# A change to a kernel

A Trainium2 kernel in raw Bass. Each change is traced through the code before it is run; then its result is given, and at the end why.

## The inputs

From the reference program:

~~~python
kernel_name = 'mk_adj_preln_d4_adj_256_01d9a2'
~~~

The reference program's inputs, by name, type and shape:

~~~text
x: float32 [4096, 256]
adj: int32 [4096, 4096]
L0_gnn_W: float32 [256, 256]
L0_gnn_a_src: float32 [256, 1]
L0_gnn_a_dst: float32 [256, 1]
L0_gnn_W_bcdt: float32 [256, 384]
L0_gnn_b_bcdt: float32 [384]
L0_gnn_abp_w: float32 [128, 256]
L0_gnn_abp_b: float32 [256]
L0_gnn_cp_w: float32 [128, 1]
L0_gnn_cp_b: float32 [1]
L0_gnn_W_hz: float32 [256, 1024]
L0_gnn_b_hz: float32 [1024]
L0_gnn_out_w: float32 [512, 256]
L0_gnn_out_b: float32 [256]
L0_gnn_fe1_w: float32 [256, 512]
L0_gnn_fe1_b: float32 [512]
L0_gnn_fe_ln_g: float32 [512]
L0_gnn_fe_ln_b: float32 [512]
L0_gnn_fe2_w: float32 [512, 256]
L0_gnn_fe2_b: float32 [256]
L0_gnn_A: float32 [128]
L0_gnn_D: float32 [1]
L0_gnn_g1_w: float32 [512, 512]
L0_gnn_g1_b: float32 [512]
L0_gnn_g_ln_g: float32 [512]
L0_gnn_g_ln_b: float32 [512]
L0_gnn_g2_w: float32 [512, 256]
L0_gnn_g2_b: float32 [256]
L0_gnn_ln_g: float32 [256]
L0_gnn_ln_b: float32 [256]
L1_gnn_W: float32 [256, 256]
L1_gnn_b: float32 [256]
L2_gnn_W: float32 [256, 256]
L2_gnn_a: float32 [512, 1]
L3_gnn_Wq: float32 [256, 256]
L3_gnn_Wk: float32 [256, 256]
L3_gnn_Wv: float32 [256, 256]
~~~

## The kernel

This version passes the check below. Parts that the changes do not touch are left out, as marked.

~~~python
import math
from contextlib import ExitStack
import concourse.bass as bass
from concourse import mybir
F32 = mybir.dt.float32
F16 = mybir.dt.float16
BF16 = mybir.dt.bfloat16
U8 = mybir.dt.uint8
I32 = mybir.dt.int32
# ... lines 10 to 16 stand in the diff
D = 256
T = N // P
R = 4
G = T // R
GW = R * P
K = D // P
S = 128
H = 512
HK = H // P
VW = D + 2
WF = D + 3
EPS = 1e-5
PSCALE = 16384.0
# ... lines 30 to 32 left out
class Steps:
    def __init__(self, sem):
        self.sem, self.base = sem, START
    def plan(self, *stages):
        self.first, self.per, self.made = {}, 0, 0
        for name, n in stages:
            self.first[name] = self.per
            self.per += n
    def at(self, rnd, stage, i=0):
        return self.base + rnd * self.per + (self.first[stage] + i + 1)
    def before(self, rnd, stage, i=0, back=1):
        assert self.base >= back * self.per
        return self.at(rnd - back, stage, i)
    def one(self, stage, i=0):
        assert self.first[stage] + i == self.made % self.per, (stage, i, self.made % self.per)
        self.made += 1
        return 1
    def close(self, rounds):
        assert self.made % self.per == 0 and self.made
        self.base += rounds * self.per
class Count:
    def __init__(self, sem):
        self.sem = sem
    def upto(self, i):
        return i + 1
# ... lines 58 to 64 stand in the diff
        at = 0
        for name, k, n in group:
            where[name] = (pack, at, k, n)
            at += k * n
        sizes.append(at)
    bias, at = {}, 0
    for name, n in [("bcdt", 2 * S), ("fe1", H), ("fe2", D), ("out", D), ("g1", H), ("g2", D), ("W1", D)]:
# ... lines 72 to 74 left out
def build(nc, a, out):
    where, sizes, bias_at, bias_n = layout()
    top = ExitStack()
# ... lines 78 to 83 left out
    def sb(stack, name, shape, dt):
        n = sum(x.split(".")[0] == name for x in named)
        named.add(f"{name}.{n}")
        return stack.enter_context(nc.sbuf_tensor(f"{name}_{n}" if n else name, shape, dt))
    def sem(name):
        return top.enter_context(nc.semaphore(name))
    with top:
        psum = top.enter_context(nc.psum_tensor("bank", [P, 8, 512], F32))
# ... lines 92 to 99 stand in the diff
        s_out = sem("out_stored")
        s_pass = [sem("dve_passed"), sem("pool_passed"), sem("pe_passed"), sem("sp_passed")]
        ident = sb(top, "ident", [P, P], F32)
        ident8 = sb(top, "ident8", [P, P], U8)
        ones = sb(top, "ones", [P, P], F32)
        ones16 = sb(top, "ones16", [P, P], F16)
        bias3 = sb(top, "bias3", [P, bias_n + bias_n % 2], F16)
# ... lines 107 to 113 stand in the diff
        dmax = sb(top, "dmax", [P, 2], F32)
        VA = sb(top, "VA", [P, 2 * T * VW], F16)
        VB = sb(top, "VB", [P, 2 * T * VW], F16)
        def value(t):
            return t[:, :]
        def rows_of(t):
            return t[:, 0:2 * T * D].bitcast(F32)
        packs = []
        BZ, BH, BABP, FEG, FEB, GG, GB = 0, 4, 8, 10, 14, 18, 22
# ... lines 123 to 127 left out
        def products(pe, out_ap, pairs, bias=None):
            todo = []
            for (sh, sl), (mh, ml) in pairs:
                todo += [(sh, mh), (sh, ml), (sl, mh)]
            if bias is not None:
                at, n = bias_at[bias]
                todo.append((ones16[:, :], bias3[:, at:at + n]))
# ... lines 135 to 144 stand in the diff
            return t[:, r * n:(r + 1) * n]
        def cols(t, k, r):
            return t[0][:, k, r * P:(r + 1) * P], t[1][:, k, r * P:(r + 1) * P]
        def transposes(pe, dst, src, ready=None):
            for r in range(R):
                if ready is not None:
                    pe.wait_ge(*ready(r))
                last = nc.tensor.transpose(dst[:, r * P:(r + 1) * P], src(r), ident[:, :])
            return last
        def v_own(V, part, t, n=D + 1):
            at = (t // R) * (2 * R * VW) + part * (R * VW) + (t % R) * VW
# ... lines 156 to 163 stand in the diff
        packs += [w_dense, w_gate]
        sdc = sb(front, "sdc", [P, T, 3], F32)
        c1 = sb(front, "c1", [P, T], F32)
        gam = sb(front, "gam", [P, T], F32)
# ... lines 168 to 170 left out
        wh = rows_of(VB)
# ... lines 172 to 176 left out
        def counts(*names):
            return [Count(stream_sem(n)) for n in names]
# ... lines 179 to 183 left out
        def early_counts(*names):
            return [Count(early_sem(n)) for n in names]
# ... lines 186 to 189 left out
        def opening():
            NB = bias_n // P
            with ExitStack() as mem, nc.Block() as block:
                first = [sb(mem, f"w_first_{p}", [P, K * WF], F16) for p in ("hi", "lo")]
# ... lines 194 to 197 left out
                hT = [[sb(mem, f"hT_{i}_{p}", [P, K, GW], F16) for p in ("hi", "lo")] for i in range(2)]
# ... lines 199 to 211 left out
                part = [sb(mem, f"part_{i}", [NB, P], F16) for i in range(3)]
# ... lines 213 to 289 left out
                def _(pool):
# ... lines 291 to 298 left out
                    nc.gpsimd.affine_select(out=ident[:, :], in_=ident[:, :], compare_op=ALU.not_equal, fill=1.0,
                                            base=0, pattern=[[-1, P]], channel_multiplier=1).then_inc(made.sem, 1)
# ... lines 301 to 353 left out
                def _(dve):
# ... lines 355 to 407 left out
                    for k in range(K):
                        for j in range(2):
                            nc.vector.tensor_tensor_reduce(
                                out=junk[:, n, :], in0=first32[:, k, 0:D], in1=vecs[:, (1 - j) * D:(2 - j) * D],
                                scale=1.0, scalar=0.0, op0=ALU.mult, op1=ALU.add,
                                accum_out=first32[:, k, D + j:D + j + 1]).then_inc(folded.sem, 1)
# ... lines 414 to 475 left out
        def first_layer():
            Q = T // R
# ... lines 478 to 483 left out
            V = value(VA)
            with ExitStack() as mem, nc.Block() as block:
# ... lines 486 to 491 left out
                whT = [sb(mem, f"whT_{p}", [P, K, GW], F16) for p in ("hi", "lo")]
                hsT = [sb(mem, f"hsT_{p}", [P, K, GW], F16) for p in ("hi", "lo")]
# ... lines 494 to 496 left out
                sT = [sb(mem, f"sT_{p}", [P, HK, 2 * P], F16) for p in ("hi", "lo")]
                feT = [sb(mem, f"feT_{p}", [P, HK, 2 * P], F16) for p in ("hi", "lo")]
                cT = [sb(mem, f"cT_{p}", [P, 2 * K, GW], F16) for p in ("hi", "lo")]
# ... lines 500 to 504 left out
                ag = sb(mem, "ag", [P, R * D], F32)
                rden = sb(mem, "rden", [P, R], F32)
                dtil = sb(mem, "dtil", [P, T], F32)
                red = sb(mem, "red", [P, 1], F32)
# ... lines 509 to 643 left out
                def _(act):
# ... lines 645 to 651 left out
                    def gam_row(g):
                        act.wait_ge(gam_spread.sem, gam_spread.upto(g))
                        if g >= 2:
                            act.wait_ge(weighed.sem, weighed.upto((g - 1) * T - 1))
                        nc.scalar.copy(gamr[:, g % 2, :], bank[AB + 1][:, :]).then_inc(gam_rowed.sem, 1)
# ... lines 657 to 715 left out
                    def fe_silu(d, j):
# ... lines 717 to 724 left out
                        for k in range(HK):
                            last = nc.scalar.activation(F[:, k * 2 * P:(k + 1) * 2 * P], chunk(b, k), ACT.Silu,
                                                        bias=col_b[:, FEB + k:FEB + k + 1],
                                                        scale=col_b[:, FEG + k:FEG + k + 1])
# ... lines 729 to 773 left out
                    def sT_high(f, j):
# ... lines 775 to 777 left out
                        nc.scalar.copy(flat(sT[0][:, :, :]), TH[:, :]).then_inc(sT_hi.sem, 1)
                    def gate_tanh(f, j):
# ... lines 780 to 782 left out
                        nc.scalar.activation(half(TH, j), bank[b][:, :], ACT.Tanh, scale=0.5).then_inc(tanhed.sem, 1)
                    def next_h(z):
# ... lines 785 to 788 left out
                        for r in range(R):
                            last = nc.scalar.activation(row(ag, r), row(xg, r), ACT.Relu, bias=xnb[:, r:r + 1],
                                                        scale=xrs[:, r:r + 1])
                        last.then_inc(h_made.sem, 1)
                    def V_high(z):
                        act.wait_ge(h_made.sem, h_made.upto(z))
                        act.wait_ge(whT_made.sem, whT_made.upto(min(z + 2, G - 1)))
                        act.wait_ge(v_lo.sem, v_lo.upto(T - 1))
                        nc.scalar.copy(own_rows(z, 0)[:, :, 0:D], four_rows(ag)).then_inc(V_hi.sem, 1)
                    act.wait_ge(s_col, 16 * col_loads)
                    act.wait_ge(dtiled.sem, dtiled.upto(0))
                    nc.scalar.activation(omega[:, :], dtil[:, :], ACT.Exp, scale=1.0 - SL).then_inc(omega_x.sem, 1)
                    act.wait_ge(lifted.sem, lifted.upto(0))
# ... lines 802 to 808 stand in the diff
                        for hq in range(HQ):
                            for u in (i * T + 2 * hq, i * T + 2 * hq + 1):
                                if i < G:
# ... lines 812 to 814 left out
                            if i == 0 and hq in (4, 6, 8):
                                if hq == 4:
                                    act.wait_ge(s_gate, 16 * 3)
                                nc.scalar.copy(gate_piece(0, hq // 2 - 2), gate32[hq // 2 - 2]).then_inc(gate_hi.sem, 1)
# ... lines 819 to 885 left out
                def _(dve):
# ... lines 887 to 1058 left out
                    def make_dl(f):
# ... lines 1060 to 1062 left out
                        nc.vector.tensor_tensor(hsr[:, :], ag[:, :], hsr[:, :], ALU.subtract).then_inc(dl_made.sem, 1)
# ... lines 1064 to 1075 left out
                    nc.vector.tensor_reduce(red[:, :], sdc[:, :, 0], AX_X, ALU.max).then_inc(reded.sem, 1)
                    nc.vector.tensor_scalar(c1[:, :], sdc[:, :, 2], kc[:, 0:1], None, ALU.add).then_inc(c1_made.sem, 1)
                    dve.wait_ge(d_spread.sem, d_spread.upto(0))
                    nc.vector.tensor_reduce(dmax[:, 0:1], bank[AB][:, 0:P], AX_X, ALU.max).then_inc(dmaxed.sem, 1)
                    dve.wait_ge(dmaxed.sem, dmaxed.upto(0))
                    nc.vector.tensor_scalar(dtil[:, :], sdc[:, :, 0], dmax[:, 0:1], None, ALU.subtract
                                            ).then_inc(dtiled.sem, 1)
                    nc.vector.tensor_scalar(gam[:, :], sdc[:, :, 1], dmax[:, 0:1], 0.0, ALU.add, ALU.max
                                            ).then_inc(lifted.sem, 1)
                    dve.wait_ge(gam_x.sem, gam_x.upto(0))
                    nc.vector.tensor_scalar(gam[:, :], gam[:, :], PSCALE, None, ALU.mult).then_inc(gam_s.sem, 1)
# ... lines 1087 to 1093 stand in the diff
                    for i in range(G + 2):
                        d, f, z = i, i - 1, i - 2
                        for hq in range(HQ):
                            u = i * T + 2 * hq
# ... lines 1098 to 1100 left out
                            if u >= 2 and u - 1 < G * T:
# ... lines 1102 to 1106 left out
                            if i == 0 and hq in (5, 7, 9):
                                dve.wait_ge(gate_hi.sem, gate_hi.upto(hq // 2 - 2))
                                nc.vector.tensor_tensor(gate_piece(1, hq // 2 - 2), gate32[hq // 2 - 2],
                                                        gate_piece(0, hq // 2 - 2), ALU.subtract).then_inc(gate_lo.sem, 1)
# ... lines 1111 to 1195 left out
                def _(pe):
# ... lines 1197 to 1213 left out
                    def gam_rows(g):
                        for r in range(R):
                            last = nc.tensor.matmul(bank[AB + 1][:, r * P:(r + 1) * P],
                                                    gam[:, g * R + r:g * R + r + 1].broadcast_to([P, P]), ident[:, :],
                                                    start=True, stop=True)
                        last.then_inc(gam_spread.sem, 1)
# ... lines 1220 to 1417 left out
        front.close()
        early.close()
        w_later = [sb(top, f"w_later_{p}", [P, sizes[2]], F16) for p in ("hi", "lo")]
# ... lines 1421 to 1428 stand in the diff
                dve.wait_ge(*ready_all)
                dve.sem_inc(s_pass[0], 1)
            for r, (src, ready) in enumerate(srcs):
                if ready is not None:
                    dve.wait_ge(*ready)
                nc.vector.bn_stats(st[:, r, :], src).then_inc(dve_s.sem, dve_s.one(names[0], r))
            dve.wait_ge(dve_s.sem, dve_s.at(g, names[0], R - 1))
            dve.sem_inc(s_pass[0], 1)
            for r in range(R):
                nc.vector.bn_aggr(mv[:, r, :], st[:, r, :]).then_inc(dve_s.sem, dve_s.one(names[1], r))
            dve.wait_ge(dve_s.sem, dve_s.at(g, names[1], R - 1))
            nc.vector.tensor_scalar(ve[:, :], mv[:, :, 1], EPS, None, ALU.add
                                    ).then_inc(dve_s.sem, dve_s.one(names[2]))
        def inverse_root(pool, g, rstd, ve, var, stage):
            pool.wait_ge(dve_s.sem, dve_s.at(g, var))
            nc.gpsimd.tensor_tensor(rstd[:, :], ve[:, :], nhalf[:, 0:R], ALU.pow
                                    ).then_inc(pool_s.sem, pool_s.one(stage))
        def shift(dve, g, nb, mv, rstd, stage, rstage):
            dve.wait_ge(pool_s.sem, pool_s.at(g, rstage))
            nc.vector.scalar_tensor_tensor(out=nb[:, :], in0=mv[:, :, 0], scalar=-1.0, in1=rstd[:, :],
                                           op0=ALU.mult, op1=ALU.mult).then_inc(dve_s.sem, dve_s.one(stage))
# ... lines 1450 to 1454 left out
        Q = T // R
        def aggregate(V, side, slope=None, wh=None, sums_first=False):
            weighted = slope is not None
            v_at = v_row if weighted else v_own
            with ExitStack() as mem, nc.Block() as block:
                mask = sb(mem, "mask", [P, MS, R * GW], U8)
                ph = sb(mem, "ph", [P, 2 * R, GW], F16)
                ag = sb(mem, "ag", [P, R * D], F32)
                rden = sb(mem, "rden", [P, R], F32)
# ... lines 1464 to 1487 stand in the diff
                def groups(eng, quad, part, make=None, between=None):
                    for q in range(Q):
                        if make is not None:
                            make(q)
                        quad(0, q)
                    if between is not None:
                        between()
                    with eng.Fori(1, G) as g:
                        for q in range(Q):
                            quad(g, q)
                            part(eng, g - 1, q)
                    for q in range(Q):
                        part(eng, G - 1, q)
                @block.sync
                def _(sp):
                    def quad(g, q):
                        eng, stage = (dve_q, "p32") if weighted else (act_q, "hi")
                        sp.wait_ge(eng.sem, eng.before(g * Q + q, stage, R - 1, MS))
                        sp.sem_inc(s_pass[3], 1)
                        sp.dma_start(mask[:, q % MS, :], mask_d[ds(g * P, P), q * (R * GW):(q + 1) * (R * GW)]
                                     ).then_inc(s_mask[q % MS], 16)
# ... lines 1509 to 1517 stand in the diff
                    with pool.Fori(0, G) as g:
                        work["pool"](pool, g)
                    work["end"](pool)
                @block.scalar
                def _(act):
                    def quad(g, q):
                        if not weighted:
                            act.wait_ge(*mask_here(g, q))
                        for r in range(R):
                            if weighted:
                                act.wait_ge(dve_q.sem, dve_q.at(g * Q + q, "p32", r))
                            act.wait_ge(pe_q.sem, pe_q.before(g * Q + q, "pv", r, 2))
# ... lines 1530 to 1549 stand in the diff
                            for r in range(R):
                                act.wait_ge(dve_s.sem, dve_s.at(g, "rden", r))
                                nc.scalar.mul(row(ag, r), bank[r][:, 0:D], rden[:, r:r + 1]
# ... lines 1553 to 1564 stand in the diff
                    def quad(g, q):
                        if not weighted:
# ... lines 1567 to 1572 stand in the diff
                                out=p32[:, r, :], in0=s_row[:, ds(g * GW, GW)],
                                scalar=omega[:, q * R + r:q * R + r + 1],
                                in1=mask[:, q % MS, r * GW:(r + 1) * GW], op0=ALU.max, op1=ALU.mult
                                ).then_inc(dve_q.sem, dve_q.one("p32", r))
                        if q == 0 and not isinstance(g, int) and sums_first:
                            denominators(g - 1)
                        for r in range(R):
                            dve.wait_ge(act_q.sem, act_q.at(n, "hi", r))
# ... lines 1581 to 1598 stand in the diff
                        for r in range(R):
                            nc.vector.reciprocal(rden[:, r:r + 1], bank[r][:, D:D + 1]
                                                 ).then_inc(dve_s.sem, dve_s.one("rden", r))
                    def part(dve, g, q):
                        if q == 0 and (not sums_first or isinstance(g, int)):
# ... lines 1604 to 1618 stand in the diff
                        n = g * Q + q
                        for r in range(R):
# ... lines 1621 to 1627 stand in the diff
                            t = q * R + r
                            for i in range(R):
                                if first:
                                    pe.wait_ge(act_s.sem, act_s.before(g, "ag", i))
# ... lines 1632 to 1634 left out
                                nc.tensor.matmul(acc, p_hi, v_at(V, 0, t), start=first, stop=False)
                                last = nc.tensor.matmul(acc, p_hi, v_at(V, 1, t), start=False,
                                                        stop=final and not weighted)
                                if weighted:
# ... lines 1639 to 1654 stand in the diff
            return nc.scalar.copy(dst, src).then_inc(act_s.sem, act_s.one(stage, i))
        def normal(act, g, h, x, nb, rs, stage="h"):
            act.wait_ge(dve_s.sem, dve_s.at(g, "nb"))
            for r in range(R):
                nc.scalar.activation(row(h, r), row(x, r), ACT.Relu, bias=nb[:, r:r + 1], scale=rs[:, r:r + 1]
                                     ).then_inc(act_s.sem, act_s.one(stage, r))
        def finish_layer1(mem, ag):
            xg = sb(mem, "xg3", [P, R * D], F32)
            xo = sb(mem, "xo1", [P, R * D], F32)
            aT = [sb(mem, f"aT_{p}", [P, K, GW], F16) for p in ("hi", "lo")]
            h = sb(mem, "h1", [P, R * D], F32)
# ... lines 1666 to 1675 stand in the diff
            wh = rows_of(VA)
            later32 = sb(mem, "later32", [P, sizes[2]], F32)
            vecs = sb(mem, "vecs2", [P, 2 * D], F32)
            junk = sb(mem, "junk2", [P, 2 * K, D], F32)
# ... lines 1680 to 1689 stand in the diff
                return later32[:, at:at + k * n].rearrange("p (k n) -> p k n", k=k)
            def sync_make(q):
                if q == 0:
                    sources = [(later(name)[:, :, 0:D], a[src].rearrange("(k p) n -> p k n", p=P)) for name, src in
                               (("W2", "L2_gnn_W"), ("W1", "L1_gnn_WT"), ("Wv", "L3_gnn_Wv"))]
# ... lines 1695 to 1698 left out
            def act_make(q):
                if q == 2:
                    nc.scalar.wait_ge(qk_turned.sem, qk_turned.upto(0))
                    nc.scalar.copy(qkT[0][:, :, :], psum[:, 4:6, :]).then_inc(qkT_hi.sem, 1)
                if q == 4:
                    nc.scalar.wait_ge(folded.sem, folded.upto(2 * K - 1))
                    nc.scalar.copy(w_later[0][:, 0:own], later32[:, 0:own]).then_inc(later_hi.sem, 1)
                    nc.scalar.wait_ge(qk_made.sem, qk_made.upto(0))
                    nc.scalar.copy(w_later[0][:, own:own + K * D], bank[6][:, :]).then_inc(later_hi.sem, 1)
            def pe_make(q):
# ... lines 1709 to 1725 left out
            def dve_make(q):
                if q == 0:
                    nc.vector.wait_ge(s_later, 16 * 6)
                    for k in range(K):
                        for j in range(2):
# ... lines 1731 to 1745 stand in the diff
                    nc.vector.wait_ge(later_hi.sem, later_hi.upto(0))
                    nc.vector.tensor_tensor(w_later[1][:, 0:own], later32[:, 0:own], w_later[0][:, 0:own], ALU.subtract
                                            ).then_inc(later_lo.sem, 1)
                    nc.vector.wait_ge(later_hi.sem, later_hi.upto(1))
                    nc.vector.tensor_tensor(w_later[1][:, own:own + K * D], bank[6][:, :],
                                            w_later[0][:, own:own + K * D], ALU.subtract).then_inc(later_lo.sem, 1)
            def sync(sp, g, q):
                if q == 3:
                    sp.wait_ge(dve_s.sem, dve_s.before(g, "x", 1))
                    sp.sem_inc(s_pass[3], 1)
                    sp.dma_start(xg[:, :], x1_d[ds(g * P, P), :]).then_inc(s_xin, 16)
            def end(pool):
                pool.wait_ge(s_xout, stores + 16 * G)
            def sums_free(act, g):
                act.wait_ge(pe_s.sem, pe_s.before(g, "aT", K - 1))
            def pool_part(pool, g):
                inverse_root(pool, g, rsx, vex, "xv", "rx")
                pool.wait_ge(dve_s.sem, dve_s.at(g, "x", 1))
                pool.sem_inc(s_pass[1], 1)
                nc.gpsimd.dma_start(x2_d[ds(g * P, P), :], xo[:, :]).then_inc(s_xout, 16)
            def act_part(act, g, q):
                if q == 1:
                    for k in range(K):
                        act.wait_ge(pe_s.sem, pe_s.at(g, "aT", k))
                        hi(aT[0][:, k, :], bank[4 + k][:, :], "aT", k)
                if q == 4:
                    normal(act, g, h, xo, nb, rsx)
                if q == 5:
                    for k in range(K):
# ... lines 1775 to 1787 stand in the diff
                        dve.wait_ge(act_s.sem, act_s.at(g, "aT", k))
                        lo(aT[1][:, k, :], bank[4 + k][:, :], aT[0][:, k, :], "aT", k)
                if q == 3:
                    dve.wait_ge(s_xin, g * 16 + (first_in + 16))
                    dve.wait_ge(s_xout, g * 16 + stores)
                    dve.sem_inc(s_pass[0], 1)
                    for j in range(2):
                        dve.wait_ge(pe_s.sem, pe_s.at(g, "lin", 2 * j + 1))
                        nc.vector.tensor_tensor(row(xo, j, 2 * D), bank[6 + j][:, :], row(xg, j, 2 * D), ALU.add
                                                ).then_inc(dve_s.sem, dve_s.one("x", j))
                    moments(dve, g, [(row(xo, r), None) for r in range(R)], stx, mvx, vex, ("xs", "xm", "xv"),
                            (dve_s.sem, dve_s.at(g, "x", 1)))
                    shift(dve, g, nb, mvx, rsx, "nb", "rx")
                if q == 5:
                    for k in range(K):
# ... lines 1803 to 1815 stand in the diff
                                   lambda r: (act_s.sem, act_s.at(g, "ag", r))
                                   ).then_inc(pe_s.sem, pe_s.one("aT", k))
                if q == 2:
                    pe.wait_ge(dve_s.sem, dve_s.at(g, "aT", K - 1))
                    pe.wait_ge(later_lo.sem, later_lo.upto(0))
                    for r in range(R):
                        products(pe, bank[6 + r // 2][:, (r % 2) * D:(r % 2 + 1) * D],
                                 [(cols(aT, k, r), w("W1", k)) for k in range(K)], "W1"
                                 ).then_inc(pe_s.sem, pe_s.one("lin", r))
                if q == 4:
                    for k in range(K):
                        transposes(pe, bank[4 + k], lambda r: h[:, r * D + k * P:r * D + (k + 1) * P],
                                   lambda r: (act_s.sem, act_s.at(g, "h", r))
# ... lines 1829 to 1839 stand in the diff
                    "sums_free": sums_free, "sync_make": sync_make, "act_make": act_make, "dve_make": dve_make,
                    "pe_make": pe_make}
        def finish_layer2(mem, ag):
# ... lines 1843 to 1846 left out
            qT = sb(mem, "qTg", [P, 2, K, GW], F16)
# ... lines 1848 to 1856 left out
            V = value(VA)
            def sync(sp, g, q):
                if q == 3:
                    sp.wait_ge(dve_s.sem, dve_s.before(g, "pos"))
                    sp.sem_inc(s_pass[3], 1)
                    sp.dma_start(xg[:, :], x2_d[ds(g * P, P), :]).then_inc(s_xin, 16)
# ... lines 1863 to 1883 left out
                        act.wait_ge(pe_s.sem, pe_s.at(g, "hT", k))
# ... lines 1885 to 1896 left out
                    dve.wait_ge(act_s.sem, act_s.at(g, "ag", R - 1))
# ... lines 1898 to 1913 left out
                        dve.wait_ge(act_s.sem, act_s.at(g, "hT", k))
# ... lines 1915 to 1930 left out
                                   ).then_inc(pe_s.sem, pe_s.one("hT", k))
                if q == 4:
                    pe.wait_ge(dve_s.sem, dve_s.at(g, "hT", K - 1))
# ... lines 1934 to 1947 left out
        def fused_attention():
# ... lines 1949 to 1957 left out
            with ExitStack() as mem, nc.Block() as block:
# ... lines 1959 to 1970 left out
                top = w_later[1][:, 0:4 * GW].bitcast(F32).rearrange("p (t n) -> p t n", t=2)
# ... lines 1972 to 2228 left out
        kT = [sb(top, f"kT_{p}", [P, K, N], F16) for p in ("hi", "lo")]
        aggregate(value(VB), finish_layer2, 0.01, rows_of(VA))
        V = value(VA)
# ... lines 2232 to 2258 left out
~~~

## The check

Each version is built for the chip and then run in the instruction-level simulator with its race detector on. The run must end, and the outputs must be finite and agree with the reference within bounds. A version can fail by a data race, a semaphore race, a deadlock, NaN or inf, wrong values, a read of memory that it has not written, or a refusal by the build. The simulator fills memory that was never written with NaN and refuses most reads of bytes that still belong to an earlier tile.

## Change 1, to the kernel above

~~~diff
--- before.py
+++ after.py
@@ -10,7 +10,6 @@
 ALU = mybir.AluOpType
 ACT = mybir.ActivationFunctionType
 AX_X = mybir.AxisListType.X
-RMAX = bass.bass_isa.ReduceOp.max
 ds = bass.ds
 P = 128
 N = 4096
@@ -58,7 +57,7 @@
 def layout():
     dense = [("fe1", K, H), ("bcdt", K, 2 * S), ("abp", 1, D), ("hz", K, 2 * H), ("out", HK, D), ("fe2", HK, D)]
     gate = [("g1", 2 * K, H), ("g2", HK, D)]
-    later = [("W1", K, D), ("W2", K, D + 1), ("Wv", K, D), ("Wqk", K, D)]
+    later = [("W1", K, D), ("W2", K, D + 2), ("Wv", K, D), ("Wqk", K, D)]
     where = {}
     sizes = []
     for pack, group in enumerate((dense, gate, later)):
@@ -92,8 +91,7 @@
         bank = [psum[:, i, :] for i in range(8)]
         pe_s, act_s, dve_s, pool_s = (Steps(sem(n)) for n in ("pe_done", "act_done", "dve_done", "pool_done"))
         pe_q, act_q, dve_q = (Steps(sem(n)) for n in ("pe_quad_done", "act_quad_done", "dve_quad_done"))
-        pre_s, act_v, dve_v = (Steps(sem(n)) for n in ("bounds_done", "act_values_done", "dve_values_done"))
-        steps = (pe_s, act_s, dve_s, pool_s, pe_q, act_q, dve_q, pre_s, act_v, dve_v)
+        steps = (pe_s, act_s, dve_s, pool_s, pe_q, act_q, dve_q)
         s_xin = sem("x_loaded")
         s_mask = [sem(f"mask_quad_loaded_{i}") for i in range(4)]
         s_xout = sem("x_stored")
@@ -107,7 +105,6 @@
         col_b = sb(top, "col_b", [P, 30], F32)
         nhalf = sb(top, "nhalf", [P, 8], F32)
         Dcol = sb(top, "Dcol", [P, 1], F32)
-        d_col = sb(top, "d_col", [P, T], F32)
         omega = sb(top, "omega", [P, T], F32)
         vprime = sb(top, "vprime", [P, T], F32)
         m_col = sb(top, "m_col", [P, T], F32)
@@ -135,10 +132,6 @@
             for i, (st, mv) in enumerate(todo):
                 last = nc.tensor.matmul(out_ap, st, mv, start=(i == 0), stop=(i == len(todo) - 1))
             return last
-        def source_rows(pe, hT, out_bank):
-            return products(pe, out_bank[:, :],
-                            [((w_src[:, k, 0, :], w_src[:, k, 1, :]), (hT[0][:, k, :], hT[1][:, k, :]))
-                             for k in range(K)])
         def v_row(V, part, t, n=D + 1):
             return V[:, ds(t * VW + part * (T * VW), n)]
         def row(t, r, n=D):
@@ -156,8 +149,8 @@
             return V[:, at:at + n]
         def four_rows(t):
             return t[:, 0:R * D].rearrange("p (r n) -> p r n", r=R)
-        def v_column(part):
-            return VA[:, part * (T * VW):(part + 1) * (T * VW)].rearrange("p (t w) -> p t w", w=VW)[:, :, D]
+        def v_column(V, part):
+            return V[:, part * (T * VW):(part + 1) * (T * VW)].rearrange("p (t w) -> p t w", w=VW)[:, :, D]
         front = ExitStack()
         w_dense = [sb(front, f"w_dense_{p}", [P, sizes[0]], F16) for p in ("hi", "lo")]
         w_gate = [sb(front, f"w_gate_{p}", [P, sizes[1]], F16) for p in ("hi", "lo")]
@@ -802,7 +795,7 @@
                     nc.scalar.activation(gam[:, :], gam[:, :], ACT.Exp, scale=SL - 1.0).then_inc(gam_x.sem, 1)
                     nc.scalar.activation(vprime[:, :], dtil[:, :], ACT.Exp, scale=SL).then_inc(v_x.sem, 1)
                     act.wait_ge(v_x.sem, v_x.upto(0))
-                    nc.scalar.copy(v_column(0), vprime[:, :]).then_inc(v_col.sem, 1)
+                    nc.scalar.copy(v_column(VA, 0), vprime[:, :]).then_inc(v_col.sem, 1)
                     gam_row(0)
                     for i in range(G + 2):
                         d, f, z = i, i - 1, i - 2
@@ -1087,7 +1080,7 @@
                     dve.wait_ge(omega_x.sem, omega_x.upto(0))
                     nc.vector.tensor_scalar(omega[:, :], omega[:, :], PSCALE, None, ALU.mult).then_inc(omega_s.sem, 1)
                     dve.wait_ge(v_col.sem, v_col.upto(0))
-                    nc.vector.tensor_tensor(v_column(1), vprime[:, :], v_column(0), ALU.subtract).then_inc(v_col.sem, 1)
+                    nc.vector.tensor_tensor(v_column(VA, 1), vprime[:, :], v_column(VA, 0), ALU.subtract).then_inc(v_col.sem, 1)
                     dve.wait_ge(s_col, 16 * col_loads)
                     dve.wait_ge(omega_s.sem, omega_s.upto(0))
                     dve.wait_ge(c1_made.sem, c1_made.upto(0))
@@ -1421,8 +1414,8 @@
         packs.append(w_later)
         w_gates = sb(top, "w_gate", [P, 2 * sizes[1]], F16)
         w_gate = [w_gates[:, i * sizes[1]:(i + 1) * sizes[1]] for i in range(2)]
-        w_src = sb(top, "w_src", [P, K, 2, P], F16)
         s_row = sb(top, "s_row", [P, N], F32)
+        ds_col = sb(top, "ds_col", [P, T, 2], F32)
         stored = [0]
         def moments(dve, g, srcs, st, mv, ve, names, ready_all=None):
             if ready_all is not None:
@@ -1464,24 +1457,26 @@
                 if weighted:
                     p32 = sb(mem, "p32", [P, R, GW], F32)
                     pl = sb(mem, "pl", [P, 2 * R, GW], F16)
-                    v32 = sb(mem, "v32", [P, R, D + 1], F32)
+                    gam = sb(mem, "gam2", [P, T], F32)
                     dtil = sb(mem, "dtil", [P, T], F32)
                     red = sb(mem, "red", [P, 1], F32)
+                    reded, d_spread, dmaxed, dtiled, lifted = (Count(sem(f"l2_{n}")) for n in (
+                        "d_reduced", "d_spread", "d_max", "d_shifted", "s_lifted"))
+                    omega_x, gam_x, v_x, omega_s, gam_s, v_col = (Count(sem(f"l2_{n}")) for n in (
+                        "omega_exp", "gam_exp", "v_exp", "omega_scaled", "gam_scaled", "v_column"))
+                    gam_spread, gam_rowed, v_hi, v_lo = (Count(sem(f"l2_{n}")) for n in (
+                        "gam_spread", "gam_rowed", "v_hi", "v_lo"))
                 work = side(mem, ag)
                 pe_q.plan(("pv", R))
                 act_q.plan(("hi", R))
                 dve_q.plan(("p32", R), ("lo", R))
-                pre_s.plan(("red", 1), ("dmax", 1), ("dtil", 1), ("omega", 1), ("vprime", 1), ("scale", 1))
-                act_v.plan(("gam", 1), ("v32", R), ("hi", R))
-                dve_v.plan(("relu", 1), ("scaled", 1), ("lo", R))
                 masks = 16 * loaded[0]
                 def slot(q, r):
                     return (q % 2) * R + r
-                def gam(j):
-                    return s_row[:, j * GW:(j + 1) * GW]
                 def mask_here(g, q):
                     return s_mask[q % MS], g * (16 * Q // MS) + (masks + 16 * (q // MS + 1))
                 def one_columns():
+                    nc.vector.wait_ge(v_lo.sem, v_lo.upto(T - 1))
                     for part, value in ((0, 1.0), (1, 0.0)):
                         view = work["V"][:, part * (T * VW):(part + 1) * (T * VW)]
                         nc.vector.memset(view.rearrange("p (t w) -> p t w", w=VW)[:, :, D:D + 1], value)
@@ -1509,9 +1504,6 @@
                     groups(sp, quad, work["sync"], work.get("sync_make"))
                 @block.gpsimd
                 def _(pool):
-                    if weighted:
-                        pool.wait_ge(pre_s.sem, pre_s.at(0, "red"))
-                        nc.gpsimd.partition_all_reduce(dmax[:, 0:1], red[:, :], P, RMAX).then_inc(pre_s.sem, 1)
                     if not weighted:
                         for x_ in streamed:
                             pool.sem_clear(x_)
@@ -1530,20 +1522,15 @@
                             nc.scalar.copy(ph[:, slot(q, r), :], p32[:, r, :] if weighted else
                                            mask[:, q % MS, r * GW:(r + 1) * GW]
                                            ).then_inc(act_q.sem, act_q.one("hi", r))
+                    def gam_row(q):
+                        act.wait_ge(gam_spread.sem, gam_spread.upto(q))
+                        nc.scalar.copy(s_row[:, q * GW:(q + 1) * GW], bank[4 + q % R][:, :]).then_inc(gam_rowed.sem, 1)
                     def make(q):
-                        act.wait_ge(dve_v.sem, dve_v.at(q, "relu"))
-                        nc.scalar.activation(gam(q), gam(q), ACT.Exp, scale=slope - 1.0
-                                             ).then_inc(act_v.sem, act_v.one("gam"))
-                        for r in range(R):
-                            act.wait_ge(dve_v.sem, dve_v.before(q, "lo", r))
-                            t = q * R + r
-                            nc.scalar.mul(v32[:, r, 0:D], wh[:, t * D:(t + 1) * D], vprime[:, t:t + 1])
-                            nc.scalar.copy(v32[:, r, D:D + 1], vprime[:, t:t + 1]
-                                           ).then_inc(act_v.sem, act_v.one("v32", r))
-                        for r in range(R):
-                            act.wait_ge(act_v.sem, act_v.at(q, "v32", r))
-                            nc.scalar.copy(v_row(V, 0, q * R + r), v32[:, r, :]
-                                           ).then_inc(act_v.sem, act_v.one("hi", r))
+                        if q + 1 < Q:
+                            gam_row(q + 1)
+                        for t in range(q * R, q * R + R):
+                            nc.scalar.mul(v_row(V, 0, t, D), wh[:, t * D:(t + 1) * D], vprime[:, t:t + 1]
+                                          ).then_inc(v_hi.sem, 1)
                     def part(act, g, q):
                         if q == 0:
                             work["sums_free"](act, g)
@@ -1553,12 +1540,15 @@
                                               ).then_inc(act_s.sem, act_s.one("ag", r))
                         work["act"](act, g, q)
                     if weighted:
-                        act.wait_ge(pre_s.sem, pre_s.at(0, "dtil"))
+                        act.wait_ge(dtiled.sem, dtiled.upto(0))
                         nc.scalar.activation(omega[:, :], dtil[:, :], ACT.Exp, scale=1.0 - slope
-                                             ).then_inc(pre_s.sem, 1)
-                        act.wait_ge(pre_s.sem, pre_s.at(0, "omega"))
-                        nc.scalar.activation(vprime[:, :], dtil[:, :], ACT.Exp, scale=slope).then_inc(pre_s.sem, 1)
-                        act.wait_ge(pre_s.sem, pre_s.at(0, "vprime"))
+                                             ).then_inc(omega_x.sem, 1)
+                        act.wait_ge(lifted.sem, lifted.upto(0))
+                        nc.scalar.activation(gam[:, :], gam[:, :], ACT.Exp, scale=slope - 1.0).then_inc(gam_x.sem, 1)
+                        nc.scalar.activation(vprime[:, :], dtil[:, :], ACT.Exp, scale=slope).then_inc(v_x.sem, 1)
+                        act.wait_ge(v_x.sem, v_x.upto(0))
+                        nc.scalar.copy(v_column(V, 0), vprime[:, :]).then_inc(v_col.sem, 1)
+                        gam_row(0)
                     groups(act, quad, part, make if weighted else work["act_make"])
                 @block.vector
                 def _(dve):
@@ -1567,6 +1557,8 @@
                             return
                         n = g * Q + q
                         dve.wait_ge(*mask_here(g, q))
+                        if isinstance(g, int):
+                            dve.wait_ge(gam_rowed.sem, gam_rowed.upto(q))
                         for r in range(R):
                             dve.wait_ge(dve_q.sem, dve_q.before(n, "lo", r))
                             nc.vector.scalar_tensor_tensor(
@@ -1581,18 +1573,11 @@
                             nc.vector.tensor_tensor(pl[:, slot(q, r), :], p32[:, r, :], ph[:, slot(q, r), :],
                                                     ALU.subtract).then_inc(dve_q.sem, dve_q.one("lo", r))
                         if isinstance(g, int):
-                            for r in range(R):
-                                dve.wait_ge(act_v.sem, act_v.at(q, "hi", r))
-                                nc.vector.tensor_tensor(v_row(V, 1, q * R + r), v32[:, r, :],
-                                                        v_row(V, 0, q * R + r), ALU.subtract
-                                                        ).then_inc(dve_v.sem, dve_v.one("lo", r))
-                    def make(q):
-                        nc.vector.tensor_scalar(gam(q), gam(q), dmax[:, 0:1], 0.0, ALU.add, ALU.max
-                                                ).then_inc(dve_v.sem, dve_v.one("relu"))
-                        dve.wait_ge(act_v.sem, act_v.at(q, "gam"))
-                        nc.vector.tensor_scalar(gam(q), gam(q), PSCALE, None, ALU.mult
-                                                ).then_inc(dve_v.sem, dve_v.one("scaled"))
-                        dve.wait_ge(dve_v.sem, dve_v.at(q, "scaled"))
+                            for t in range(q * R, q * R + R):
+                                dve.wait_ge(v_hi.sem, v_hi.upto(t))
+                                nc.vector.scalar_tensor_tensor(
+                                    out=v_row(V, 1, t, D), in0=wh[:, t * D:(t + 1) * D], scalar=vprime[:, t:t + 1],
+                                    in1=v_row(V, 0, t, D), op0=ALU.mult, op1=ALU.subtract).then_inc(v_lo.sem, 1)
                     def denominators(g):
                         dve.wait_ge(pe_q.sem, pe_q.at(g * Q + (Q - 1), "pv", R - 1))
                         dve.wait_ge(act_s.sem, act_s.before(g, "ag", R - 1))
@@ -1604,15 +1589,24 @@
                             denominators(g)
                         work["dve"](dve, g, q)
                     if weighted:
-                        nc.vector.tensor_reduce(red[:, :], d_col[:, :], AX_X, ALU.max).then_inc(pre_s.sem, 1)
-                        dve.wait_ge(pre_s.sem, pre_s.at(0, "dmax"))
-                        nc.vector.tensor_scalar(dtil[:, :], d_col[:, :], dmax[:, 0:1], None, ALU.subtract
-                                                ).then_inc(pre_s.sem, 1)
-                        dve.wait_ge(pre_s.sem, pre_s.at(0, "vprime"))
+                        nc.vector.tensor_reduce(red[:, :], ds_col[:, :, 0], AX_X, ALU.max).then_inc(reded.sem, 1)
+                        dve.wait_ge(d_spread.sem, d_spread.upto(0))
+                        nc.vector.tensor_reduce(dmax[:, 0:1], bank[4][:, 0:P], AX_X, ALU.max).then_inc(dmaxed.sem, 1)
+                        dve.wait_ge(dmaxed.sem, dmaxed.upto(0))
+                        nc.vector.tensor_scalar(dtil[:, :], ds_col[:, :, 0], dmax[:, 0:1], None, ALU.subtract
+                                                ).then_inc(dtiled.sem, 1)
+                        nc.vector.tensor_scalar(gam[:, :], ds_col[:, :, 1], dmax[:, 0:1], 0.0, ALU.add, ALU.max
+                                                ).then_inc(lifted.sem, 1)
+                        dve.wait_ge(gam_x.sem, gam_x.upto(0))
+                        nc.vector.tensor_scalar(gam[:, :], gam[:, :], PSCALE, None, ALU.mult).then_inc(gam_s.sem, 1)
+                        dve.wait_ge(omega_x.sem, omega_x.upto(0))
                         nc.vector.tensor_scalar(omega[:, :], omega[:, :], PSCALE, None, ALU.mult
-                                                ).then_inc(pre_s.sem, 1)
-                        dve.wait_ge(pre_s.sem, pre_s.at(0, "scale"))
-                    groups(dve, quad, part, make if weighted else work["dve_make"], one_columns if weighted else None)
+                                                ).then_inc(omega_s.sem, 1)
+                        dve.wait_ge(v_col.sem, v_col.upto(0))
+                        nc.vector.tensor_tensor(v_column(V, 1), vprime[:, :], v_column(V, 0), ALU.subtract
+                                                ).then_inc(v_col.sem, 1)
+                        dve.wait_ge(omega_s.sem, omega_s.upto(0))
+                    groups(dve, quad, part, None if weighted else work["dve_make"], one_columns if weighted else None)
                 @block.tensor
                 def _(pe):
                     def quad(g, q):
@@ -1621,7 +1615,9 @@
                             if weighted:
                                 pe.wait_ge(dve_q.sem, dve_q.at(n, "lo", r))
                                 if isinstance(g, int):
-                                    pe.wait_ge(dve_v.sem, dve_v.at(q, "lo", r))
+                                    pe.wait_ge(v_lo.sem, v_lo.upto(q * R + r))
+                                    if q * R + r == 0:
+                                        pe.wait_ge(v_col.sem, v_col.upto(1))
                             else:
                                 pe.wait_ge(act_q.sem, act_q.at(n, "hi", r))
                             first, final = q == 0 and r == 0, q == Q - 1 and r == R - 1
@@ -1639,16 +1635,31 @@
                                     last = nc.tensor.matmul(acc, pl[:, slot(q, r), c], v_at(V, 0, t),
                                                             start=False, stop=final)
                             last.then_inc(pe_q.sem, pe_q.one("pv", r))
-                    groups(pe, quad, work["pe"], work.get("pe_make"))
+                    def gam_rows(q):
+                        if q >= R:
+                            pe.wait_ge(gam_rowed.sem, gam_rowed.upto(q - R))
+                        for r in range(R):
+                            t = q * R + r
+                            last = nc.tensor.matmul(bank[4 + q % R][:, r * P:(r + 1) * P],
+                                                    gam[:, t:t + 1].broadcast_to([P, P]), ident[:, :],
+                                                    start=True, stop=True)
+                        last.then_inc(gam_spread.sem, 1)
+                    def make(q):
+                        if 1 <= q <= Q - R:
+                            gam_rows(q + R - 1)
+                    if weighted:
+                        pe.wait_ge(reded.sem, reded.upto(0))
+                        nc.tensor.matmul(bank[4][:, 0:P], red[:, 0:1].broadcast_to([P, P]), ident[:, :],
+                                         start=True, stop=True).then_inc(d_spread.sem, 1)
+                        pe.wait_ge(gam_s.sem, gam_s.upto(0))
+                        for q in range(R):
+                            gam_rows(q)
+                    groups(pe, quad, work["pe"], make if weighted else work["pe_make"])
             loaded[0] += G * Q // MS
             for x_ in (pe_s, act_s, dve_s, pool_s):
                 x_.close(G)
             for x_ in (pe_q, act_q) + ((dve_q,) if weighted else ()):
                 x_.close(G * Q)
-            if weighted:
-                pre_s.base += 6
-                act_v.close(Q)
-                dve_v.close(Q)
         def lo(dst, src, hi_part, stage, i):
             return nc.vector.tensor_tensor(dst, src, hi_part, ALU.subtract).then_inc(dve_s.sem, dve_s.one(stage, i))
         def hi(dst, src, stage, i):
@@ -1666,10 +1677,10 @@
             hT = [sb(mem, f"h1T_{p}", [P, K, GW], F16) for p in ("hi", "lo")]
             stx, mvx, vex, rsx = stats_tiles(mem, "x1")
             nb = sb(mem, "nb3", [P, R], F32)
-            pe_s.plan(("aT", K), ("lin", R), ("hT", K), ("srow", 1), ("wh", R))
-            act_s.plan(("ag", R), ("aT", K), ("h", R), ("hT", K), ("srow", 1), ("wh", R))
+            pe_s.plan(("aT", K), ("lin", R), ("hT", K), ("wh", R))
+            act_s.plan(("ag", R), ("aT", K), ("h", R), ("hT", K), ("wh", 1))
             dve_s.plan(("rden", R), ("aT", K), ("x", 2), ("xs", R), ("xm", R), ("xv", 1), ("nb", 1), ("hT", K),
-                       ("d", R))
+                       ("ds", 1))
             pool_s.plan(("rx", 1))
             first_in, stores = 0, stored[0]
             stored[0] += 16 * G
@@ -1680,10 +1691,8 @@
             qk32 = sb(mem, "qk32", [P, 2, K, D], F32)
             qkT = [sb(mem, f"qkT_{p}", [P, K, 2 * D], F16) for p in ("hi", "lo")]
             own = where["Wqk"][1]
-            src_col = sb(mem, "src_col", [P, K], F32)
             s_later = sem("later_loaded")
             folded, later_hi, later_lo = (Count(sem(n)) for n in ("later_folded", "later_hi", "later_lo"))
-            src_hi = Count(sem("src_hi"))
             qk_turned, qkT_hi, qkT_lo, qk_made = (Count(sem(n)) for n in ("qk_turned", "qkT_hi", "qkT_lo", "qk_made"))
             def later(name):
                 _, at, k, n = where[name]
@@ -1731,15 +1740,8 @@
                             nc.vector.tensor_tensor_reduce(
                                 out=junk[:, 2 * k + j, :], in0=later("W2")[:, k, 0:D], in1=vecs[:, j * D:(j + 1) * D],
                                 scale=1.0, scalar=0.0, op0=ALU.mult, op1=ALU.add,
-                                accum_out=later("W2")[:, k, D:D + 1] if j else src_col[:, k:k + 1]
+                                accum_out=later("W2")[:, k, D + 1 - j:D + 2 - j]
                                 ).then_inc(folded.sem, 1)
-                    for k in range(K):
-                        nc.vector.wait_ge(folded.sem, folded.upto(2 * k))
-                        nc.vector.tensor_scalar(w_src[:, k, 0, :], ones[:, :], src_col[:, k:k + 1], None, ALU.mult
-                                                ).then_inc(src_hi.sem, 1)
-                        nc.vector.wait_ge(src_hi.sem, src_hi.upto(k))
-                        nc.vector.scalar_tensor_tensor(out=w_src[:, k, 1, :], in0=ones[:, :], scalar=src_col[:, k:k + 1],
-                                                       in1=w_src[:, k, 0, :], op0=ALU.mult, op1=ALU.subtract)
                     nc.vector.wait_ge(qkT_hi.sem, qkT_hi.upto(0))
                     nc.vector.tensor_tensor(qkT[1][:, :, :], psum[:, 4:6, :], qkT[0][:, :, :], ALU.subtract
                                             ).then_inc(qkT_lo.sem, 1)
@@ -1775,13 +1777,9 @@
                         act.wait_ge(pe_s.sem, pe_s.at(g, "hT", k))
                         hi(hT[0][:, k, :], bank[4 + k][:, :], "hT", k)
                 if q == 7:
-                    act.wait_ge(pe_s.sem, pe_s.at(g, "srow"))
-                    nc.scalar.copy(s_row[:, ds(g * GW, GW)], bank[4][:, :]
-                                   ).then_inc(act_s.sem, act_s.one("srow"))
-                    for r in range(R):
-                        act.wait_ge(pe_s.sem, pe_s.at(g, "wh", r))
-                        nc.scalar.copy(wh[:, ds(g * (R * D) + r * D, D)], bank[(5, 6, 7, 4)[r]][:, 0:D]
-                                       ).then_inc(act_s.sem, act_s.one("wh", r))
+                    act.wait_ge(dve_s.sem, dve_s.at(g, "ds"))
+                    nc.scalar.copy(wh[:, ds(g * (R * D), R * D)].rearrange("p (r n) -> p r n", r=R), psum[:, 4:8, 0:D]
+                                   ).then_inc(act_s.sem, act_s.one("wh"))
             def dve_part(dve, g, q):
                 if q == 1:
                     for k in range(K):
@@ -1803,13 +1801,12 @@
                         dve.wait_ge(act_s.sem, act_s.at(g, "hT", k))
                         lo(hT[1][:, k, :], bank[4 + k][:, :], hT[0][:, k, :], "hT", k)
                 if q == 7:
-                    for r in range(R):
-                        dve.wait_ge(act_s.sem, act_s.at(g, "wh", r))
-                        nc.vector.tensor_copy(d_col[:, ds(g * R + r, 1)], bank[(5, 6, 7, 4)[r]][:, D:D + 1]
-                                              ).then_inc(dve_s.sem, dve_s.one("d", r))
+                    dve.wait_ge(pe_s.sem, pe_s.at(g, "wh", R - 1))
+                    nc.vector.tensor_copy(ds_col[:, ds(g * R, R), :], psum[:, 4:8, D:D + 2]
+                                          ).then_inc(dve_s.sem, dve_s.one("ds"))
             def pe_part(pe, g, q):
                 if q == 0:
-                    pe.wait_ge(dve_s.sem, dve_s.before(g, "d", R - 1))
+                    pe.wait_ge(act_s.sem, act_s.before(g, "wh"))
                     pe.wait_ge(later_lo.sem, later_lo.upto(1))
                     for k in range(K):
                         transposes(pe, bank[4 + k], lambda r: ag[:, r * D + k * P:r * D + (k + 1) * P],
@@ -1829,11 +1826,8 @@
                                    ).then_inc(pe_s.sem, pe_s.one("hT", k))
                 if q == 6:
                     pe.wait_ge(dve_s.sem, dve_s.at(g, "hT", K - 1))
-                    source_rows(pe, hT, bank[4]).then_inc(pe_s.sem, pe_s.one("srow"))
                     for r in range(R):
-                        if r == R - 1:
-                            pe.wait_ge(act_s.sem, act_s.at(g, "srow"))
-                        products(pe, bank[(5, 6, 7, 4)[r]][:, 0:D + 1],
+                        products(pe, bank[4 + r][:, 0:D + 2],
                                  [(cols(hT, k, r), w("W2", k)) for k in range(K)]
                                  ).then_inc(pe_s.sem, pe_s.one("wh", r))
             return {"sync": sync, "pool": pool_part, "act": act_part, "dve": dve_part, "pe": pe_part, "end": end,
~~~

### Trace

1. Hunks in order.
- `RMAX` goes. "later" `W2` grows from D+1 to D+2 columns.
- `pre_s`, `act_v`, `dve_v` leave the `Steps` list; `d_col` and `source_rows` go.
- `v_column` takes V; the first-layer calls all pass VA.
- `w_src` goes, `ds_col` [128,32,2] F32 comes.
- In `aggregate`: `v32` goes, `gam2` comes, 15 `l2_` counters come, `one_columns` gains a wait, and the Pool all-reduce goes.
- ScalarE gets `gam_row` and writes V directly. VectorE computes V's low part from `wh`. TensorE gets `gam_rows`, using banks 4 to 7.
- In `finish_layer1`: `srow` goes, `wh` is one ScalarE copy, `ds` one VectorE copy, and the products use bank 4+r.

2. Sizes. T=32, R=4, Q=G=8, GW=512. The later pack is 512+516+512+512 = 2052 columns, and `own` is 1540. The attention view `w_later[1][:, 0:4 * GW]` needs 2048, so it fits. SBUF shrinks: `v32` (4112 bytes), `w_src` (1024) and `d_col` (128) leave, while `ds_col` (256) and `gam2` (128) arrive with a few bytes of pack. No space sum is needed.

3. Which folded column is d and which is s? `accum_out=later("W2")[:, k, D + 1 - j:D + 2 - j]` puts j=1 at column D and j=0 at D+1. Formerly j=1 went to D, read into `d_col`, and j=0 went to `src_col`. So `ds_col[..., 0]` is d and `[..., 1]` is s, as `red`, `dtil` and `gam` use them. ScalarE waits `folded.upto(2 * K - 1)`, that is 4, before splitting columns 0 to 1539, so both new columns are written first. The low part follows `later_hi`.

4. Banks in `finish_layer1`, round g. `hT` sits in banks 4 and 5, and `lin` in 6 and 7. Products go to bank 4+r after `dve_s.at(g, "hT", K - 1)`. VectorE's `lo` waits for ScalarE's `hT` read, and VectorE waited on its own `x` reads of 6 and 7 earlier through `moments`. All four banks are therefore free. The output is 258 columns, inside one bank.

Do VectorE and ScalarE then read the same bank at once? VectorE waits `pe_s.at(g, "wh", R - 1)` and copies `psum[:, 4:8, D:D + 2]`. ScalarE waits `dve_s.at(g, "ds")` before its copy. The next round's transposes wait `act_s.before(g, "wh")`, which comes after both reads. The PSUM page's same-bank collision rule is respected.

5. Step plans. `act_s`: ag 4, aT 2, h 4, hT 2, wh 1. The issue order at q 0, 1, 4, 5, 7 matches, and `one("wh")` has i=0. `dve_s` ends with hT, ds; `pe_s` ends with hT, wh. Both match the calls. `wh` receives 1024 floats per round, viewed 4 by 256, against PSUM 4 by 256; round 7 ends at 8192 = T·D. `ds_col` rows 4g to 4g+3 cover 32.

6. Layer 2 preamble. VectorE reduces `ds_col` to `red` and raises `reded`. TensorE multiplies broadcast `red` by the identity into bank 4 columns 0 to 127; entry [m,n] is red[n]. VectorE's maximum along n gives the global maximum on every partition, replacing the Pool reduction. Then `dtil` follows `dmaxed`, and `gam` is relu(s+dmax). ScalarE makes omega, gam and vprime; VectorE scales gam after `gam_x` and omega after `omega_x`. Each same-engine reuse has a wait: `dmaxed`, `v_x`, `omega_s`.

Could `gam_rows(0)` overwrite bank 4 while the maximum is read? TensorE waits `gam_s`, which descends from `gam_x`, `lifted` and `dmaxed`. No.

7. Gam rows. Rows 0 to 3 go into banks 4 to 7 at once. The four `start=True` matmuls per bank write disjoint columns and accumulate nothing; the PSUM page says the flag clears bits and keeps data. TensorE's `make(1)` to `make(4)` produce rows 4 to 7, each waiting for `gam_rowed.upto(q - R)`: row 4 waits row 0, row 7 waits row 3.

Is there a cycle? ScalarE copies row 0, then `make(q)` copies row q+1. Row 4 is wanted in ScalarE `make(3)`; TensorE issues it after quad(0,0), which needs ScalarE and VectorE quad 0 only. Row 7 is wanted in `make(6)` and is issued after TensorE quad(0,3). ScalarE quad(0,2) needs pv of quad 0. Each of these dependencies points to an earlier quad, so no cycle appears among them.

8. Are all `s_row` bytes written before use? VectorE quad(0,q) reads only columns 0 to 511 yet waits `gam_rowed.upto(q)`; at q=7 that is 8, covering 4096 columns before the loop reads `ds(g * GW, GW)`. Layer-2 parts that reuse banks 4 to 7 start on TensorE after quad(0,7), which waits VectorE's lo of that quad, hence all eight row reads.

9. V values. High: `nc.scalar.mul(v_row(V, 0, t, D), ...)` raises `v_hi`. Low: VectorE waits `v_hi.upto(t)` and forms wh·vprime minus high; both tensors start at partition 0 in SBUF and the scalar is [P,1] F32. V is VB and `wh` lies in VA, so there is no overlap. Column D is filled by `v_column(V, 0)` and `(V, 1)`, stride 258, matching `v_row`. TensorE at t=0 waits `v_col.upto(1)`, value 2, and for every t waits `v_lo.upto(t)`; with these all 257 columns exist in both parts. The value 1 of `v_col` can come only from ScalarE, since VectorE's increment follows its wait for it.

10. The new VectorE reads of `wh` raise a question: `one_columns` writes VA, the same bytes. It now waits `v_lo.upto(T - 1)`, value 32, and VectorE had waited all 32 `v_hi`, so both engines' reads are over. Later ScalarE writes into VA come behind `dve_s` rden waits, which VectorE raises after that wait. Without the line this would be a race; with it the bytes are free.

11. Names. `gam` and the counters are bound only when weighted, and only weighted paths use them: `one_columns` is passed only then, and `make if weighted` guards TensorE and ScalarE. VectorE passes None for `make`. The non-weighted TensorE path takes `work["pe_make"]`, which `finish_layer1` returns. Fifteen semaphores replace four (`pre_s`, `act_v`, `dve_v`, `src_hi`); the total cannot be formed from the printed lines.

12. Weighing. No fault was found. The riskiest access is VectorE's read of `wh` in VA beside the memset of VA's columns, closed by `nc.vector.wait_ge(v_lo.sem, v_lo.upto(T - 1))`. What remains is the unseen semaphore total and the builder's handling of `rearrange` on a dynamic slice. The forecast is a pass.

Verdict before the run: it passes the check (chance of passing: 87 in 100).

### Result

The version passed the check. It also gave the right result on a Trainium2 chip.

## Why change 1 passed

A near version failed with a data race:

~~~text
RaceCondition: Single-core race (core 0)
WRITE(VA) without proper synchronization with prior op READ(VA) which is DVE instruction #1680, but this WRITE is only synchronized with DVE instructions through #1675.
[cut]
~~~

From that version to this one:

~~~diff
--- before.py
+++ after.py
@@ -1477,4 +1477,5 @@
                     return s_mask[q % MS], g * (16 * Q // MS) + (masks + 16 * (q // MS + 1))
                 def one_columns():
+                    nc.vector.wait_ge(v_lo.sem, v_lo.upto(T - 1))
                     for part, value in ((0, 1.0), (1, 0.0)):
                         view = work["V"][:, part * (T * VW):(part + 1) * (T * VW)]
~~~

The riskiest spot is VectorE's new read of layer 2's `wh`, which lies in VA (`rows_of(VA)`): `in0=wh[:, t * D:(t + 1) * D]`. After the last quad of group 0, VectorE calls `one_columns`, which memsets a column of VA. Reader and writer sit on one queue, and the checker does not take issue order there as completion.

`nc.vector.wait_ge(v_lo.sem, v_lo.upto(T - 1))` waits for 32, one increment per low-part instruction, so every such read has completed before the memset.

The near version lacks only that wait. Its message names a WRITE(VA) ordered with VectorE through #1675 against a READ(VA) by VectorE #1680. The pair is likely the second memset and the last quad's first `wh` read (t = 28): only part 1's columns reach the last quad's `wh` rows, and four `lo` subtracts stand between that quad's last `p32` instruction, which the waits on ScalarE's "hi" cover, and that read. The message does not print the lines.

In the kernel before the change VectorE read `v32`, not `wh`. ScalarE read `wh`, and VectorE's wait on `act_v` "hi" covered those reads.

The deciding rule, that a VectorE overwrite of bytes that an earlier VectorE instruction reads must be synchronized with that read, comes from the message. The Trainium skill's VectorE page measures only read-after-write there; write-after-read on the chip is not stated, and the near version is not run on it.

The trace in hindsight. Step 10 decided it: it asked about `one_columns` writing VA, quoted the new wait, counted 32, and said "Without the line this would be a race", which the near version's message bears out.

In step 10, "Later ScalarE writes into VA" rests on left-out lines of `finish_layer2`; step 12's doubts, the semaphore total and `rearrange` on a dynamic slice, are settled for this build by the pass. The recounts hold: 2052 pack columns, 1540 in `own`, 15 counters, 8 gam rows, and row 7 issued in `make(4)`.

To carry over. When a change makes an engine read a buffer that the same engine later overwrites, check for a wait that covers the last reader, or an explicit drain, before the overwrite; program order on the VectorE queue did not satisfy the race detector here.
